# A change to a kernel

A Trainium2 kernel in Tile for eight cores. Each change is traced through the code before it is run; then its result is given, and at the end why.

## The inputs

From the reference program:

~~~python
kernel_name = 'mk_conv_seq_d1_conv_nhwc768_1b4fcf'
_drawn_inputs = setup_float32
def setup_float32(seed: int = 0):
    np.random.seed(seed)
    _w = jnp.asarray
    def _rec_inputs():
        import jax
        import jax.numpy as jnp
        _gk = jax.random.key(0)
        x = -4.65e-05 + 0.9999 * jax.random.normal(jax.random.fold_in(_gk, 1), (4, 128, 128, 768), jnp.float32)
        return x
    x = _rec_inputs()
    def _L0_conv_setup():
        import jax, jax.numpy as jnp
        import numpy as np
        HIDDEN = 768
        NUM_BLOCKS = 8
        BLOCK = HIDDEN // NUM_BLOCKS
        FACTOR = 1
        LAMBDA = 0.01
        SCALE = 0.02
        def _softshrink(v, lam):
            return jnp.sign(v) * jnp.maximum(jnp.abs(v) - lam, 0.0)
        key = jax.random.key(0)
        k0, k1, k2, k3, k4 = jax.random.split(key, 5)
        B, H, W, C = (4, 128, 128, HIDDEN)
        x = jax.random.normal(k0, (B, H, W, C), dtype=jnp.float32)
        w1 = SCALE * jax.random.normal(k1, (2, NUM_BLOCKS, BLOCK, BLOCK * FACTOR), dtype=jnp.float32)
        b1 = SCALE * jax.random.normal(k2, (2, NUM_BLOCKS, BLOCK * FACTOR), dtype=jnp.float32)
        w2 = SCALE * jax.random.normal(k3, (2, NUM_BLOCKS, BLOCK * FACTOR, BLOCK), dtype=jnp.float32)
        b2 = SCALE * jax.random.normal(k4, (2, NUM_BLOCKS, BLOCK), dtype=jnp.float32)
        return {'x': x, 'w1': w1, 'b1': b1, 'w2': w2, 'b2': b2}
    _L0_conv_all = _L0_conv_setup()
    _L0_conv_in = {k: v for k, v in _L0_conv_all.items() if k in ('w1', 'b1', 'w2', 'b2', )}
    del _L0_conv_all
    return {
        "x": x,
        "L0_conv_w1": _L0_conv_in["w1"],
        "L0_conv_b1": _L0_conv_in["b1"],
        "L0_conv_w2": _L0_conv_in["w2"],
        "L0_conv_b2": _L0_conv_in["b2"],
    }
def setup_float32(seed=0):
    import zlib
    import numpy as np
    out = dict(_drawn_inputs(seed))
    spreads = {}
    factors = {'L0_conv_b1': 8.0}
    for name, (base, spread) in spreads.items():
        noise = np.random.default_rng([zlib.crc32(name.encode()), seed]).standard_normal(out[name].shape)
        drawn = base * np.exp(spread * noise) if base else spread * noise
        out[name] = jnp.asarray(drawn.astype(out[name].dtype))
    for name, factor in factors.items():
        out[name] = (out[name] * factor).astype(out[name].dtype)
    return out
def setup_inputs():
    return {k: jnp.asarray(v).astype(jnp.bfloat16) for k, v in setup_float32(0).items()}
~~~

## The kernel

This version passes the check below.

~~~python
import numpy as np
import ml_dtypes
import concourse.bass as bass
from concourse import mybir
from concourse.replica_groups import get_cc_xor_peer_info
BF = mybir.dt.bfloat16
F32 = mybir.dt.float32
ALU = mybir.AluOpType
ACTF = mybir.ActivationFunctionType
POOL = mybir.EngineType.Pool
SP = mybir.EngineType.SP
PE = mybir.EngineType.PE
ACT = mybir.EngineType.Activation
DVE = mybir.EngineType.DVE
N = 128
C = 96
CH = 768
LAM = 0.01
NB = 4
def input_shard_spec():
    blk = ("core_a", "core_b", "hbm")
    return {
        "L0_conv_w1": (None, blk, None, None),
        "L0_conv_b1": (None, blk, None),
        "L0_conv_w2": (None, blk, None, None),
        "L0_conv_b2": (None, blk, None),
    }
def _tables():
    th = 2 * np.pi / N
    s = 1 / np.sqrt(N)
    k = np.arange(N)
    kw = np.arange(65)
    ho = np.arange(1, 64)
    a = th * np.outer(k, kw)
    fwe = np.stack([np.cos(a), -np.sin(a)], -1).reshape(N, 130) * s
    fwo = np.stack([-np.sin(a), -np.cos(a)], -1).reshape(N, 130) * s
    rc = np.concatenate([np.cos(th * np.outer(kw, k)), np.sin(th * np.outer(ho, k))], 0) * s
    rc[0] *= 0.5
    rc[64] *= 0.5
    r5 = np.concatenate([np.cos(th * np.outer(k, kw)), np.sin(th * np.outer(k, ho))], 1) * s
    a2 = th * np.outer(np.arange(64), k)
    sg = (-1.0) ** k
    fe = np.stack([2 * np.cos(a2), -2 * np.sin(a2)], 1) * s
    fo = np.stack([2 * np.sin(a2), 2 * np.cos(a2)], 1) * s
    fe[0, 0], fe[0, 1] = s, sg * s
    fo[0, 0], fo[0, 1] = -sg * s, s
    eye = np.eye(N)
    flip = eye[(-k) % N]
    parts = {
        "fwe": fwe, "fwo": fwo, "rc": rc, "r5": r5,
        "fe": fe.reshape(N, N), "fo": fo.reshape(N, N),
        "me": (eye + flip) / 2, "md": (eye - flip) / 2, "mdn": -(eye - flip) / 2,
        "ih": eye / 2, "ihn": -eye / 2,
    }
    offs, o = {}, 0
    for n, v in parts.items():
        offs[n] = (o, o + v.shape[1])
        o += v.shape[1]
    return np.concatenate(list(parts.values()), 1).astype(ml_dtypes.bfloat16), offs
def kernel(tc, ins, outs):
    nc = tc.nc
    x, out = ins["x"], outs[0]
    tab, offs = _tables()
    xw = x.rearrange("b h w c -> b w h c")
    ow = out.rearrange("b h w c -> b w h c")
    with (
        tc.sbuf_pool(name="const", bufs=1) as cpool,
        tc.sbuf_pool(name="big", bufs=1) as big,
        tc.sbuf_pool(name="gs", bufs=3) as gsp,
        tc.sbuf_pool(name="sh", bufs=2) as shp,
        tc.sbuf_pool(name="qs", bufs=2) as qsp,
        tc.psum_pool(name="ps", bufs=8) as pp,
    ):
        ct = cpool.tile([N, tab.shape[1]], BF, name="ct")
        hi = np.float32(ml_dtypes.bfloat16(-LAM))
        lamt = np.repeat([[hi], [-LAM - hi]], 192, 1).astype(ml_dtypes.bfloat16)
        ind = np.zeros((1, N, 130), ml_dtypes.bfloat16)
        ind[0, 0] = 1
        tabd = nc.inline_tensor(tab, name="dft_tables")
        T = {n: ct[:, a:b] for n, (a, b) in offs.items()}
        wm = cpool.tile([C + 1, 2, 192], BF, name="wm")
        w4r = cpool.tile([C + 3, 192], BF, name="w4r")
        w4i = cpool.tile([C, 192], BF, name="w4i")
        xfs = [big.tile([N, N, C], BF, name=f"xf{i}") for i in range(2)]
        a1 = big.tile([C + 1, N, 130], BF, name="a1")
        nc.gpsimd.dma_start(out=a1[C:C + 1], in_=nc.inline_tensor(ind, name="row0_mask")[:, :, :])
        osp = big.tile([N, N, C], BF, name="osp")
        eo = big.tile([N, C, N], BF, name="eo")
        spec = big.tile([N, 384], BF, name="spec")
        o1s = [big.tile([C + 3, 2, 2, N], BF, name=f"o1_{i}") for i in range(3)]
        for t in o1s:
            nc.gpsimd.memset(t[C:C + 3], 1.0)
        rts = [big.tile([N, 17, C], BF, name=f"rt{i}") for i in range(4)]
        hx = big.tile([N, 17, C], BF, name="hx")
        stages = [big.tile([N, 8, CH], BF, name=f"stage{i}") for i in range(NB)]
        busy = {"A": 0.0, "V": 0.0}
        def evac(dst, src, n):
            if busy["A"] + n / 1.2 + 52 <= busy["V"] + n / 0.96 + 65:
                busy["A"] += n / 1.2 + 52
                nc.scalar.copy(dst, src)
            else:
                busy["V"] += n / 0.96 + 65
                nc.vector.tensor_copy(dst, src)
        def keep_warm(n):
            ps = pp.tile([N, 512], F32, name="ps")
            for _ in range(n):
                nc.tensor.matmul(ps[:, 0:260], lhsT=ct[:, 0:N], rhs=ct[:, 0:260], start=True, stop=True)
        raws = {}
        folded = []
        off = {e: e.partition_id() * C for e in (nc.sync,)}
        def rows(e, u, a, b, c=None):
            return xw[u, :, a:b, bass.ds(off[e], C) if c is None else slice(c, c + C)]
        def span(q):
            lo = 8 * q + 1
            return [(0, lo, lo + 8), (8, 121 - lo, 129 - lo)] + ([(16, 0, 1)] if q == 7 else [])
        segs = [(8 * q + 1, 8) for q in range(7)] + [(57, 4), (61, 4)]
        def fetch0(q):
            lo, k = segs[q]
            n = 3 if q == 8 else k
            if q == 8:
                nc.sync.dma_start(out=osp[:, 0:1, :], in_=rows(nc.sync, 0, 0, 1))
            nc.sync.dma_start(out=osp[:, lo:lo + k, :], in_=rows(nc.sync, 0, lo, lo + k))
            nc.sync.dma_start(out=osp[:, 129 - lo - n:129 - lo, :], in_=rows(nc.sync, 0, 129 - lo - n, 129 - lo))
        def fold0(q):
            lo, k = segs[q]
            n = 3 if q == 8 else k
            xf = xfs[0]
            ra, rv = osp[:, lo:lo + k, :], osp[:, 128 - lo:128 - lo - k:-1, :]
            nc.vector.tensor_add(xf[:, lo:lo + k, :], ra, rv)
            nc.vector.tensor_sub(xf[:, 64 + lo:64 + lo + n, :], ra[:, 0:n], rv[:, 0:n])
            if q == 8:
                nc.gpsimd.tensor_add(xf[:, 0:1, :], osp[:, 0:1, :], osp[:, 0:1, :])
            busy["V"] += 110 * k
        def fetch(u, q):
            rt = rts[q % 4]
            if u == 1:
                for p, h, e in span(q):
                    nc.sync.dma_start(out=rt[:, p:p + e - h, :], in_=rows(nc.sync, u, h, e))
            raws[u, q] = rt[:, 0:8, :], rt[:, 15:7:-1, :], rt[:, 16:17, :]
        def fold(u, q):
            xf = xfs[u % 2]
            lo = 8 * q + 1
            n = 7 if q == 7 else 8
            ra, rv, r0 = raws.pop((u, q))
            ds = []
            ds.append((nc.gpsimd if u == 1 else nc.vector).tensor_add(xf[:, lo:lo + 8, :], ra, rv))
            ds.append(nc.gpsimd.tensor_sub(xf[:, 64 + lo:64 + lo + n, :], ra[:, 0:n], rv[:, 0:n]))
            if q == 7:
                ds.append(nc.gpsimd.tensor_add(xf[:, 0:1, :], r0, r0))
            folded.extend(ds)
            if u > 1:
                busy["V"] += 450
        def s1(u, q):
            xf = xfs[u % 2]
            lo, k = segs[q] if u == 0 else (8 * q + 1, 8)
            end = lo + k == 65
            ev = list(range(lo, lo + k))
            od = list(range(64 + lo, 64 + lo + k - end))
            groups = [lst[g:g + 3] for lst in (ev, od) for g in range(0, len(lst), 3)] + ([[0]] if end else [])
            for g in groups:
                ps = pp.tile([N, 512], F32, name="ps")
                for i, r in enumerate(g):
                    fw = T["fwe"] if r < 65 else T["fwo"]
                    nc.tensor.matmul(ps[0:C, i * 130:(i + 1) * 130], lhsT=xf[:, r, :], rhs=fw, start=True, stop=True)
                m = len(g)
                evac(a1[0:C, g[0]:g[0] + m, :], ps[0:C, 0:m * 130].rearrange("p (a b) -> p a b", a=m), m * 130)
                yield 67 * m
        def mix(kws, gs):
            m = len(kws)
            ps = pp.tile([N, 512], F32, name="ps")
            for i, kw in enumerate(kws):
                o = ps[:, i * 192:(i + 1) * 192]
                nc.tensor.matmul(o, lhsT=a1[:, :, 2 * kw], rhs=wm[:, 0, :], start=True, stop=False)
                nc.tensor.matmul(o, lhsT=a1[0:C, :, 2 * kw + 1], rhs=wm[0:C, 1, :], start=False, stop=True)
            evac(gs[:, 0:m * 192], ps[:, 0:m * 192], m * 192)
        def hdft(m, gs, o1):
            ps = pp.tile([N, 512], F32, name="ps")
            for ri in range(2):
                for i in range(m):
                    nc.tensor.matmul(ps[0:C, (ri * m + i) * N:(ri * m + i + 1) * N],
                                     lhsT=gs[:, i * 192 + ri * C:i * 192 + (ri + 1) * C], rhs=T["rc"],
                                     start=True, stop=True)
            busy["A"] += m * 213 + 52
            nc.scalar.activation(o1[0:C, :, 0:m, :], ps[0:C, 0:2 * m * N].rearrange("p (r a b) -> p r a b", r=2, a=m),
                                 ACTF.Relu)
        def mlp(m, o1):
            ps = pp.tile([N, 512], F32, name="ps")
            for i in range(m):
                o = ps[:, i * 192:(i + 1) * 192]
                nc.tensor.matmul(o, lhsT=o1[:, 0, i, :], rhs=w4r[:], start=True, stop=False)
                nc.tensor.matmul(o, lhsT=o1[0:C, 1, i, :], rhs=w4i[:], start=False, stop=True)
            sh = shp.tile([N, 384], BF, name="sh")
            busy["A"] += m * 160 + 52
            nc.scalar.activation(sh[:, 0:m * 192], ps[:, 0:m * 192], ACTF.Relu)
            return ps, sh
        def shrink(m, dst, ps, sh):
            busy["V"] += m * 200 + 65
            nc.vector.scalar_tensor_tensor(dst, ps[:, 0:m * 192], 2 * LAM, sh[:, 0:m * 192], op0=ALU.add, op1=ALU.min)
        def loop(u):
            todo = [(0, 64)] + [(k, k + 1) for k in range(1, 63, 2)] + [(63,)]
            n = len(todo)
            of = osp[:].rearrange("p s c -> p (s c)")
            gst, o1t, vt = {}, {}, {}
            for i in range(n + 5):
                if 0 <= i - 5:
                    kws = todo[i - 5]
                    dst = spec[:] if i == 5 else of[:, 2 * kws[0] * C:2 * (kws[0] + len(kws)) * C]
                    shrink(len(kws), dst, *vt.pop(i - 5))
                if i == 8:
                    special()
                if i < n:
                    gst[i] = gsp.tile([N, 384], BF, name="gs")
                    mix(todo[i], gst[i])
                if 0 <= i - 2 < n:
                    o1t[i - 2] = o1s[(u * n + i) % 3]
                    hdft(len(todo[i - 2]), gst.pop(i - 2), o1t[i - 2])
                if 0 <= i - 4 < n:
                    vt[i - 4] = mlp(len(todo[i - 4]), o1t.pop(i - 4))
                yield 1050 if 4 <= i < n else 700
        def special():
            ps = pp.tile([N, 512], F32, name="ps")
            r0, i0, r6, i6 = (spec[:, j * C:(j + 1) * C] for j in range(4))
            nc.tensor.matmul(ps[:, 0:C], lhsT=T["me"], rhs=r0, start=True, stop=False)
            nc.tensor.matmul(ps[:, 0:C], lhsT=T["mdn"], rhs=i6, start=False, stop=True)
            nc.tensor.matmul(ps[:, C:2 * C], lhsT=T["md"], rhs=i0, start=True, stop=False)
            nc.tensor.matmul(ps[:, C:2 * C], lhsT=T["me"], rhs=r6, start=False, stop=True)
            evac(osp[:, 0:2, :], ps[:, 0:2 * C].rearrange("p (a b) -> p a b", a=2), 192)
        def s5(u):
            busy["A"] = busy["V"] = max(busy.values())
            for g in range(0, C, 4):
                ps = pp.tile([N, 512], F32, name="ps")
                for i in range(4):
                    nc.tensor.matmul(ps[:, i * N:(i + 1) * N], lhsT=osp[:, :, g + i], rhs=T["r5"], start=True, stop=True)
                for a in ((0, 2) if g >= C - 8 else (0,)):
                    k = 2 if g >= C - 8 else 4
                    evac(eo[:, g + a:g + a + k, :], ps[:, a * N:(a + k) * N].rearrange("p (a b) -> p a b", a=k), k * N)
                yield
        def s6(u, j):
            xf = xfs[u % 2]
            st = stages[(u * 16 + j) % NB]
            last = j == 15
            h0 = 4 * j + 1
            nq = 3 if last else 4
            eoh = eo[:].rearrange("p c s -> p s c")
            def half(fm, im, col, row, n):
                ps = pp.tile([N, 512], F32, name="ps")
                nc.tensor.matmul(ps[:, 0:n * C], lhsT=T[fm], rhs=eoh[:, col:col + n, :], start=True, stop=False)
                nc.tensor.matmul(ps[:, 0:n * C], lhsT=T[im], rhs=xf[:, row:row + n, :], start=False, stop=True)
                return ps
            P = half("fe", "ih", h0, h0, 4)
            Q = half("fo", "ihn", 64 + h0, 64 + h0, nq)
            busy["A"] += 372
            busy["V"] += 930
            pv = P[:, 0:4 * C].rearrange("p (a b) -> p a b", a=4)
            qs = qsp.tile([N, 4, C], F32, name="qs")
            nc.scalar.copy(qs[:, 0:nq, :], Q[:, 0:nq * C].rearrange("p (a b) -> p a b", a=nq))
            qv = qs[:, 0:nq, :]
            nc.vector.tensor_sub(st[:, 0:nq, 0:C], pv[:, 0:nq], qv)
            if last:
                nc.scalar.copy(st[:, 3:4, 0:C], pv[:, 3:4])
                nc.vector.tensor_add(st[:, 6:3:-1, 0:C], pv[:, 0:nq], qv)
                Z = half("fe", "ih", 0, 0, 1)
                nc.scalar.copy(st[:, 7:8, 0:C], Z[:, 0:C].unsqueeze(1))
            else:
                nc.vector.tensor_add(st[:, 7:3:-1, 0:C], pv, qv)
        with tc.collective(replica_groups=[list(range(8))], shared_outs=[s[:] for s in stages + rts], sems=2 * NB + 4) as cc:
            arr, crd, axs = cc.sems[:NB], cc.sems[NB:2 * NB], cc.sems[2 * NB:]
            pieces = [(u, q) for u in (2, 3) for q in range(8)]
            helper = {p: 1 + k % 7 for k, p in enumerate(pieces)}
            load_at, push_at, take_at, fold_at = {}, {}, {}, {}
            for u, q in pieces:
                i0 = 16 * (u - 2)
                load_at.setdefault(i0 + 2 * q, []).append((u, q))
                push_at.setdefault(i0 + max(4, 2 * q + 2), []).append((u, q))
                take_at.setdefault(i0 + max(4, 2 * q + 2) + 2, []).append((u, q))
                fold_at.setdefault(i0 + max(6, 2 * q + 5), []).append((u, q))
            stores = {}
            def send(u, j):
                i = u * 16 + j
                b = i % NB
                st = stages[b]
                h0 = 4 * j + 1
                for arm in tc.SwitchCoreId([POOL, SP], n=128):
                    r = arm.logical % 8
                    if r:
                        p = get_cc_xor_peer_info(arm.logical, r)
                        for v, q in load_at.get(i, ()):
                            for a, h, e in span(q):
                                nc.sync.dma_start(out=rts[q % 4][:, a:a + e - h, :], in_=rows(nc.sync, v, h, e, r * C))
                            if helper[v, q] == r:
                                for a, h, e in span(q):
                                    nc.sync.dma_start(out=hx[:, a:a + e - h, :], in_=rows(nc.sync, v, h, e, 0))
                        if i >= NB:
                            cc.wait_inc(crd[b], 1, block_collective=True)
                        cc.remote_dma_fused([bass.RemoteDMATransfer(
                            dma_engine_mask=p.peer_dma_mask,
                            pieces=[([st[:, q, 0:C]],
                                     [bass.Dst(st[:, q, r * C:(r + 1) * C], rid=p.peer_routing_id, pnc=p.peer_pid,
                                               write_sem=arr[b].sem)]) for q in range(8)])])
                        for v, q in push_at.get(i, ()):
                            if helper[v, q] == r:
                                m = 17 if q == 7 else 16
                                cc.remote_dma_fused([bass.RemoteDMATransfer(
                                    dma_engine_mask=p.peer_dma_mask,
                                    pieces=[([hx[:, 0:m, :]], [bass.Dst(rts[q % 4][:, 0:m, :], rid=p.peer_routing_id,
                                                                        pnc=p.peer_pid, write_sem=axs[q % 4].sem)])])])
                    else:
                        cc.wait_entry_barrier(synchronizes=[st[:]])
                        tot = sum(bin(get_cc_xor_peer_info(arm.logical + q, q).peer_dma_mask).count("1")
                                  for q in range(1, 8))
                        cc.wait_inc(arr[b], tot, acquire=[st[:]])
                        if j == 15:
                            stores.setdefault((i, arm.logical), []).append(nc.sync.dma_start(out=ow[u, :, 61:68, :], in_=st[:, 0:7, :]))
                            stores.setdefault((i, arm.logical), []).append(nc.sync.dma_start(out=ow[u, :, 0:1, :], in_=st[:, 7:8, :]))
                        else:
                            stores.setdefault((i, arm.logical), []).append(nc.sync.dma_start(out=ow[u, :, h0:h0 + 4, :], in_=st[:, 0:4, :]))
                            stores.setdefault((i, arm.logical), []).append(nc.sync.dma_start(out=ow[u, :, 125 - h0:129 - h0, :], in_=st[:, 4:8, :]))
                        for v, q in take_at.get(i, ()):
                            k = helper[v, q]
                            m = get_cc_xor_peer_info(arm.logical + k, k).peer_dma_mask
                            cc.wait_inc(axs[q % 4], bin(m).count("1"), acquire=[rts[q % 4][:]])
            def credit(i):
                if i < 0 or i + NB >= 64:
                    return
                b = i % NB
                for arm in tc.SwitchCoreId([POOL], n=128):
                    if arm.logical % 8 == 0:
                        ps = [get_cc_xor_peer_info(arm.logical, q) for q in range(1, 8)]
                        used, ts = 0, []
                        for p in sorted(ps, key=lambda p: bin(p.peer_dma_mask).count("1")):
                            m = p.peer_dma_mask & ~used
                            m &= -m
                            used |= m
                            ts.append(bass.RemoteDMATransfer(dma_engine_mask=m, dsts=[bass.Dst(
                                None, rid=p.peer_routing_id, pnc=p.peer_pid, write_sem=crd[b].sem)]))
                        sig = cc.remote_dma_fused(ts)
                        for d in stores[i, arm.logical] + folded:
                            tc.add_manual_dep(sig.ins, d.ins.name, mybir.DependencyInfo(
                                mybir.DependencyClass.Sync, mybir.DependencyReason.DATA), reason="stage chunk stored")
                folded.clear()
            def first(u):
                for q in range(8):
                    yield from s1(u, q)
                yield from loop(u)
            def main():
                for q in range(9):
                    fetch0(q)
                nc.sync.dma_start(out=ct[:, 260:], in_=tabd[:, 260:])
                fold0(0)
                for q in range(9):
                    if q < 8:
                        fold0(q + 1)
                    run(s1(0, q))
                    keep_warm(4 if q < 6 else 2 if q < 8 else 6)
                at = (2, 3, 4, 5, 12, 16, 20, 24)
                ahead = first(1)
                for k, _ in enumerate(loop(0)):
                    if k >= 33:
                        keep_warm((2, 3, 4, 5, 9)[k - 33])
                    for q in range(8):
                        if k == at[q]:
                            fetch(1, q)
                        if k == at[q] + 7:
                            fold(1, q)
                run(s5(0))
                for u in range(4):
                    total, done = (0, 0) if u == 3 else (128 * 67 + 33 * 1050 + 4 * 700, 0)
                    g = (ahead if u == 0 else first(u + 1)) if u < 3 else iter(())
                    for j in range(16):
                        s6(u, j)
                        send(u, j)
                        credit(u * 16 + j - 2)
                        while done < total * j / 14 and not (u and j < 4 and done > 67 * (96 if j < 2 else 112)):
                            d = next(g, None)
                            if d is None:
                                break
                            done += d
                        for v, q in fold_at.get(u * 16 + j, ()):
                            fetch(v, q)
                            fold(v, q)
                    for _ in g:
                        pass
                    if u < 3:
                        run(s5(u + 1))
            def run(g):
                for _ in g:
                    pass
            nc.scalar.preload_act_table(ACTF.Relu)
            nc.scalar.dma_start(out=ct[:, 0:260], in_=tabd[:, 0:260])
            w1, w2 = ins["L0_conv_w1"], ins["L0_conv_w2"]
            b1, b2 = ins["L0_conv_b1"], ins["L0_conv_b2"]
            for p in range(2):
                nc.gpsimd.dma_start(out=wm[0:C, 0, p * C:(p + 1) * C], in_=w1[p, 0])
                nc.gpsimd.dma_start(out=wm[C:C + 1, 0, p * C:(p + 1) * C], in_=b1[p])
                nc.gpsimd.dma_start(out=w4r[0:C, p * C:(p + 1) * C], in_=w2[p, 0])
                nc.gpsimd.dma_start(out=w4r[C:C + 1, p * C:(p + 1) * C], in_=b2[p])
            nc.gpsimd.tensor_copy(wm[0:C, 1, C:], wm[0:C, 0, 0:C])
            nc.gpsimd.tensor_scalar_mul(wm[0:C, 1, 0:C], wm[0:C, 0, C:], -1.0)
            nc.gpsimd.tensor_copy(w4i[:, C:], w4r[0:C, 0:C])
            nc.gpsimd.tensor_scalar_mul(w4i[:, 0:C], w4r[0:C, C:], -1.0)
            nc.gpsimd.tensor_scalar_mul(wm[C:C + 1, 0, :], wm[C:C + 1, 0, :], 2 * N ** 0.5)
            nc.gpsimd.dma_start(out=w4r[C + 1:C + 3, :], in_=nc.inline_tensor(lamt, name="lam_rows")[:, :])
            with tc.manual_schedule(engines={PE, ACT, DVE}):
                main()
~~~

## The check

Each version is built for the chip and then run in the instruction-level simulator with its race detector on. The run must end, and the outputs must be finite and agree with the reference within bounds. A version can fail by a data race, a semaphore race, a deadlock, NaN or inf, wrong values, a read of memory that it has not written, or a refusal by the build. The simulator fills memory that was never written with NaN and refuses most reads of bytes that still belong to an earlier tile. Tile gives a tile its slot at its first write; tiles of one tag take their slots in the order in which the code first writes them, while other ready work may be reordered; a deadlock over slots is found when the kernel is built.

## Change 1, to the kernel above

~~~diff
--- before.py
+++ after.py
@@ -292,18 +292,15 @@
                                     nc.sync.dma_start(out=hx[:, a:a + e - h, :], in_=rows(nc.sync, v, h, e, 0))
                         if i >= NB:
                             cc.wait_inc(crd[b], 1, block_collective=True)
-                        cc.remote_dma_fused([bass.RemoteDMATransfer(
-                            dma_engine_mask=p.peer_dma_mask,
-                            pieces=[([st[:, q, 0:C]],
-                                     [bass.Dst(st[:, q, r * C:(r + 1) * C], rid=p.peer_routing_id, pnc=p.peer_pid,
-                                               write_sem=arr[b].sem)]) for q in range(8)])])
+                        pieces = [([st[:, q, 0:C]],
+                                   [bass.Dst(st[:, q, r * C:(r + 1) * C], rid=p.peer_routing_id, pnc=p.peer_pid,
+                                             write_sem=arr[b].sem)]) for q in range(8)]
                         for v, q in push_at.get(i, ()):
                             if helper[v, q] == r:
                                 m = 17 if q == 7 else 16
-                                cc.remote_dma_fused([bass.RemoteDMATransfer(
-                                    dma_engine_mask=p.peer_dma_mask,
-                                    pieces=[([hx[:, 0:m, :]], [bass.Dst(rts[q % 4][:, 0:m, :], rid=p.peer_routing_id,
-                                                                        pnc=p.peer_pid, write_sem=axs[q % 4].sem)])])])
+                                pieces.append(([hx[:, 0:m, :]], [bass.Dst(rts[q % 4][:, 0:m, :], rid=p.peer_routing_id,
+                                                                          pnc=p.peer_pid, write_sem=axs[q % 4].sem)]))
+                        cc.remote_dma_fused([bass.RemoteDMATransfer(dma_engine_mask=p.peer_dma_mask, pieces=pieces)])
                     else:
                         cc.wait_entry_barrier(synchronizes=[st[:]])
                         tot = sum(bin(get_cc_xor_peer_info(arm.logical + q, q).peer_dma_mask).count("1")
@@ -315,29 +312,29 @@
                         else:
                             stores.setdefault((i, arm.logical), []).append(nc.sync.dma_start(out=ow[u, :, h0:h0 + 4, :], in_=st[:, 0:4, :]))
                             stores.setdefault((i, arm.logical), []).append(nc.sync.dma_start(out=ow[u, :, 125 - h0:129 - h0, :], in_=st[:, 4:8, :]))
+                        credit(i - 2, arm)
                         for v, q in take_at.get(i, ()):
                             k = helper[v, q]
                             m = get_cc_xor_peer_info(arm.logical + k, k).peer_dma_mask
                             cc.wait_inc(axs[q % 4], bin(m).count("1"), acquire=[rts[q % 4][:]])
-            def credit(i):
+                if i >= 2:
+                    folded.clear()
+            def credit(i, arm):
                 if i < 0 or i + NB >= 64:
                     return
                 b = i % NB
-                for arm in tc.SwitchCoreId([POOL], n=128):
-                    if arm.logical % 8 == 0:
-                        ps = [get_cc_xor_peer_info(arm.logical, q) for q in range(1, 8)]
-                        used, ts = 0, []
-                        for p in sorted(ps, key=lambda p: bin(p.peer_dma_mask).count("1")):
-                            m = p.peer_dma_mask & ~used
-                            m &= -m
-                            used |= m
-                            ts.append(bass.RemoteDMATransfer(dma_engine_mask=m, dsts=[bass.Dst(
-                                None, rid=p.peer_routing_id, pnc=p.peer_pid, write_sem=crd[b].sem)]))
-                        sig = cc.remote_dma_fused(ts)
-                        for d in stores[i, arm.logical] + folded:
-                            tc.add_manual_dep(sig.ins, d.ins.name, mybir.DependencyInfo(
-                                mybir.DependencyClass.Sync, mybir.DependencyReason.DATA), reason="stage chunk stored")
-                folded.clear()
+                ps = [get_cc_xor_peer_info(arm.logical, q) for q in range(1, 8)]
+                used, ts = 0, []
+                for p in sorted(ps, key=lambda p: bin(p.peer_dma_mask).count("1")):
+                    m = p.peer_dma_mask & ~used
+                    m &= -m
+                    used |= m
+                    ts.append(bass.RemoteDMATransfer(dma_engine_mask=m, dsts=[bass.Dst(
+                        None, rid=p.peer_routing_id, pnc=p.peer_pid, write_sem=crd[b].sem)]))
+                sig = cc.remote_dma_fused(ts)
+                for d in stores[i, arm.logical] + folded:
+                    tc.add_manual_dep(sig.ins, d.ins.name, mybir.DependencyInfo(
+                        mybir.DependencyClass.Sync, mybir.DependencyReason.DATA), reason="stage chunk stored")
             def first(u):
                 for q in range(8):
                     yield from s1(u, q)
@@ -356,7 +353,7 @@
                 ahead = first(1)
                 for k, _ in enumerate(loop(0)):
                     if k >= 33:
-                        keep_warm((2, 3, 4, 5, 9)[k - 33])
+                        keep_warm((2, 3, 4, 5, 3)[k - 33])
                     for q in range(8):
                         if k == at[q]:
                             fetch(1, q)
@@ -369,7 +366,6 @@
                     for j in range(16):
                         s6(u, j)
                         send(u, j)
-                        credit(u * 16 + j - 2)
                         while done < total * j / 14 and not (u and j < 4 and done > 67 * (96 if j < 2 else 112)):
                             d = next(g, None)
                             if d is None:
~~~

### Trace

1. The hunks in order.
 - Hunk 1a: in `send`, for arms with `r` nonzero, the eight-piece transfer of `st` and the occasional transfer of `hx` become one `RemoteDMATransfer`. Its list `pieces` has eight entries signalling `arr[b].sem` and at times a ninth signalling `axs[q % 4].sem`.
 - Hunk 1b: in the arm `r == 0`, `credit(i - 2, arm)` now runs after the stores and before the `axs` wait.
 - Hunk 1c: `folded.clear()` moves to the end of `send`, under `if i >= 2`.
 - Hunk 1d: `credit` takes `arm` and loses its own `SwitchCoreId([POOL], n=128)`.
 - Hunk 2: the last `keep_warm` count goes from 9 to 3.
 - Hunk 3: the call `credit(u * 16 + j - 2)` after `send` goes.

2. Names and indentation. `pieces` inside `send` becomes a local of `send`. The outer list `pieces = [(u, q) ...]` is read only by the loop that fills `load_at`, `push_at`, `take_at` and `fold_at`, and by `helper`, all outside `send`. Could the local be read before it is assigned? In a nonzero arm it is assigned just ahead of the `push_at` loop, and the `r == 0` arm never reads it. `credit` is defined after `send` but before `main()` runs. Both names resolve.

3. How many pieces can one transfer hold? `push_at` is `i0 + max(4, 2*q + 2)`, so for u=2, q=0 and q=1 both land at i=4, then q=2 at 6, up to q=7 at 16. At i=4 the helpers are 1 and 2, so arm 1 appends q=0 and arm 2 appends q=1. At i=20 the two helpers are 2 and 3. No arm ever appends more than one piece; the maximum is nine.

4. Contents of `hx` at the push. Core 1 helps k=0, 7, 14: it loads at 0, 14, 28 and pushes at 4, 16, 30. Core 2 helps k=1, 8, 15: loads at 2, 16, 30, pushes at 4, 20, 32. Core 7 helps k=6, 13: loads at 12, 26, pushes at 14, 28. Every load precedes its push by at least two trips, and the next load follows the push. For q=7, m=17 and `span(7)` fills position 16 as well; otherwise m=16 and positions 0 to 15 are filled. Nothing unwritten is sent.

5. Shapes and bytes of the ninth piece. Source and destination are `[128, m, 96]` bf16, 3072 or 3264 contiguous bytes per partition, with partitions in dim 0. They are the same operands as in the former separate transfer, and the same engines `p.peer_dma_mask` move them. The descriptor total per trip does not grow.

6. Increments. Does the mixed list still give each semaphore its count? Core 0 waits for `tot`, the sum of the seven masks' bit counts, on `arr[b]`, and for one mask's bit count on `axs[q % 4]`. Eight pieces naming `arr[b].sem` already give one increment per engine of the mask, not eight, or `tot` would be too small. So increments are posted per engine and grouped over pieces. The semaphore is an argument of each `Dst`, so the ninth may name another. Whether the builder groups by semaphore or demands one semaphore per transfer is not in the printed lines, and the Trainium skill does not say. With grouping by semaphore, `arr` and `axs` receive their old counts. The printed lines show no wrong count; this remains the open risk.

7. Does an increment still mean landed data? The Trainium skill's DMA page says the semaphore write is strongly ordered after every earlier write of that SDMA engine, and only the full count means all data has landed. Each wait asks for the full count over the mask, so `st` and `rts` are complete when acquired. If `arr` is posted only after the ninth piece, the store starts later but correctly.

8. Does fusion delay core 0 into a cycle? The transfer at i=4 on core 1 needs `st` from `s6`, `crd[0]`, and `hx` loaded from DRAM by SP at i=0. None needs core 0's trip-4 arrival. `credit(0)` is sent on core 0 in trip 2, after the stores of trip 0. No cycle.

9. Credits by hand. Trips 0 and 1 call `credit(-2)` and `credit(-1)`, which return. Trip 2 sends for chunk 0, which the peers consume at i=4 on `crd[0]`. In general the credit sent at trip t carries chunk t-2 and is consumed at t+2. The last one: trip 61 calls `credit(59)`, 59+4=63, sent; trip 62 calls `credit(60)`, 64, returns. Peers wait for i=4 to 63, sixty waits against chunks 0 to 59. Equal.

10. Keys and arms. `credit` reads `stores[i, arm.logical]` with i two lower; the `r == 0` arm of trip i filled that key for every logical id that is a multiple of 8, the same ids that now call `credit`. Trip 15's stores use the same key form. No missing key.

11. `folded`. Is it cleared before all arms have read it? The `if i >= 2` stands at the level of `for arm`, so all arms with `r == 0` see the same list. Formerly the clear followed the credit in the same trip, before that trip's folds; now it does too. Trips 0 and 1 formerly returned before the clear and now skip it, so unit 1's folds are still held at trip 2. For trips 62 and 63 the clear is new, but no credit follows.

12. Reuse of `rts`. (2,4) is pushed at 10 into `rts[0]`, last holding (2,0), folded at the end of trip 6. The push follows the wait for `credit(6)`, sent in trip 8, whose dependencies include the folds of trips 6 and 7. (2,0) at trip 4 reuses `rts[0]` after unit 1's folds, named in the credit of trip 2. (3,0) at 20 follows (2,4), folded at 13. The crd wait still stands before the fused transfer, so these writes stay ordered.

13. Moving the credit ahead of the `axs` wait: can `axs` be incremented again before its wait? `axs[0]` is taken for (2,0) at trip 6; the next increment comes from the push at 10, released by the credit of trip 8. The wait at trip 6 is in an earlier switch block. For (3,4), pushed at 26, the credit goes at trip 24 and the take of (3,0) was at 22. Ordered with a whole trip to spare. Similarly `arr[b]` waited at i is next incremented at i+4, behind the credit at i+2.

14. Does the larger block wait on itself? The signal waits on stores of trip i-2, issued by an earlier block, and on folds traced before trip i. A vector fold at trip i-1 needs takes of trip i-1 or before. Even if the whole block waits at entry for them, nothing it waits for needs its own sends. Earlier placement than the `axs` wait only loosens the chain.

15. Hunk 2: the tuple still has five entries for k=33 to 37, since `n + 5` is 38. `keep_warm` writes a PSUM tile nobody reads, with `start=True`; fewer matmuls change only time.

16. Weighing. Counts, buffer reuse and credit order all close on printed lines. The riskiest new access is the ninth piece with its own semaphore in one transfer; it is supported by `write_sem` being per `Dst` and by the waits on bit counts, though not proved. The forecast is that the version passes, with a builder refusal or a missing increment as the alternatives.

Verdict before the run: it passes the check (chance of passing: 73 in 100).

### Result

The version passed the check.

## Why change 1 passed

A near version failed with a data race:

~~~text
concourse.bass_interp.WorkerRaceCondition: Worker process crashed during simulation: 1 (exit code 1)
Worker 1 raised bass_rust.RaceCondition: Multi-core race on rt1_130: prior op issued by core 0, current op issued by core 2 (detected on core 0)
WRITE(rt1_130) without proper synchronization with prior op READ(rt1_130) which is core 0 Pool instruction #36, but this WRITE is only synchronized with core 0 Pool instructions through #32.
[cut]
~~~

From that version to this one:

~~~diff
--- before.py
+++ after.py
@@ -318,5 +318,6 @@
                             m = get_cc_xor_peer_info(arm.logical + k, k).peer_dma_mask
                             cc.wait_inc(axs[q % 4], bin(m).count("1"), acquire=[rts[q % 4][:]])
-                folded.clear()
+                if i >= 2:
+                    folded.clear()
             def credit(i, arm):
                 if i < 0 or i + NB >= 64:
~~~

The easiest place to break is the release of `rts` to the helpers' pushes. `fold(1, q)` reads `rts` on Pool and puts its instructions in `folded`; the first signal that takes them as dependencies is `credit(0, arm)` in trip 2. In trips 0 and 1 `credit` returns at `if i < 0`, so the list has to survive both.

`if i >= 2:` before `folded.clear()` ensures that. In the near version the clear was unconditional, so trip 0 emptied the list and the signal of trip 2 named no fold of unit 1. At trip 4 core 2 is the helper of (2, 1): it passes `cc.wait_inc(crd[b], 1, block_collective=True)` on that credit and pushes `hx` into core 0's `rts[1]`.

The message reports that pair of cores: a WRITE to `rt1_130` by core 2 against a READ by core 0 Pool instruction #36, synchronized only through #32. The read is likely in `fold(1, 5)`, the last unit 1 fold on `rts[1]`. The old `credit` protected this by returning before its own `folded.clear()`.

The rule comes from the code and the message: a remote write is ordered after a local read only if a signal that the writer's core has awaited depends, directly or through other waits, on that read being complete. The Trainium skill's GPSIMD page agrees that Pool issue order does not make an earlier instruction complete.

On a chip. No chip run of this version is shown, and a pass in the simulator leaves that open.

The trace in hindsight. The forecast was right. Step 11 decided it, with step 12 on unit 1's folds; step 16 ranked another access as riskiest.

Step 12 is false in "whose dependencies include the folds of trips 6 and 7": the signal of trip 8 has only trip 7's. The fold of (2,0) in trip 6 is named by `credit(5)`, sent in trip 7 and awaited at trip 9; that blocking wait holds the push at 10.

Step 13's reason, "in an earlier switch block", orders nothing: that `wait_inc` executes nothing. The fold, which reads the acquired `rts`, waits for the count, and the credit of trip 7 depends on the fold. Step 14's "only loosens the chain" is false for the same reason: the `axs` wait holds no engine, so moving the credit ahead of it loosens nothing.

Step 6 left open how increments are grouped in a mixed transfer; the pass settles that for the build and simulator.

To carry over. When a signal and the clearing of its dependency list are split apart, check the trips in which the signal returns early: the list must survive until a signal has really taken the reads that the peers' next writes must follow.
